# A change to a kernel

A Trainium2 kernel in Tile for eight cores. Each change is traced through the code before it is run; then its result is given, and at the end why.

## The inputs

From the reference program:

~~~python
kernel_name = 'mk_macaron_d1_jaxref_r8_84b541'
_drawn_inputs = setup_float32
def setup_float32(seed: int=0):
    np.random.seed(seed)
    _w = jnp.asarray
    def _L0_attn_setup():
        import jax, jax.numpy as jnp
        import numpy as np
        B, T, C = (64, 32, 128)
        N_HEAD, HEAD_SIZE, KV_RANK = (16, 64, 128)
        BLOCK_SIZE = 32
        key = jax.random.key(0)
        ks = jax.random.split(key, 5)
        HD = N_HEAD * HEAD_SIZE
        def init(k, shape):
            fan_in = shape[0]
            bound = 1.0 / np.sqrt(fan_in)
            return jax.random.uniform(k, shape, jnp.float32, -bound, bound)
        return {'x': jax.random.normal(ks[0], (B, T, C), jnp.float32), 'w_kv_down': init(ks[1], (C, KV_RANK)), 'w_kv_up': init(ks[2], (KV_RANK, 2 * HD)), 'w_q': init(ks[3], (C, HD)), 'w_out': init(ks[4], (HD, C))}
    _L0_attn_in = _L0_attn_setup()
    def _L0_ffn_setup():
        import jax, jax.numpy as jnp
        import numpy as np
        import math
        MAX_NORM = 0.95
        CURVATURE = 1.0
        TOP_K = 2
        EPS = 1e-07
        def _project_to_ball(x):
            norm = jnp.clip(jnp.linalg.norm(x, axis=-1, keepdims=True), EPS, None)
            scale = jnp.where(norm > MAX_NORM, MAX_NORM / norm, jnp.ones_like(norm))
            return x * scale
        key = jax.random.key(0)
        ks = jax.random.split(key, 8)
        B, N, D, E, F = (2, 256, 128, 8, 512)
        x = jax.random.normal(ks[0], (B, N, D), dtype=jnp.float32)
        c = jax.random.normal(ks[1], (E, D), dtype=jnp.float32)
        centroids = c / jnp.linalg.norm(c, axis=-1, keepdims=True) * 0.5
        Wp = jax.random.normal(ks[2], (D, D), dtype=jnp.float32) * 0.02
        bp = jnp.zeros((D,), dtype=jnp.float32)
        W1 = jax.random.normal(ks[3], (E, D, F), dtype=jnp.float32) * 0.02
        b1 = jnp.zeros((E, F), dtype=jnp.float32)
        W2 = jax.random.normal(ks[4], (E, F, D), dtype=jnp.float32) * 0.02
        b2 = jnp.zeros((E, D), dtype=jnp.float32)
        return {'x': x, 'centroids': centroids, 'Wp': Wp, 'bp': bp, 'W1': W1, 'b1': b1, 'W2': W2, 'b2': b2}
    _L0_ffn_in = _L0_ffn_setup()
    _d = {'L0_attn_x': _L0_attn_in['x'], 'L0_attn_w_kv_down': _L0_attn_in['w_kv_down'], 'L0_attn_w_kv_up': _L0_attn_in['w_kv_up'], 'L0_attn_w_q': _L0_attn_in['w_q'], 'L0_attn_w_out': _L0_attn_in['w_out'], 'L0_ffn_centroids': _L0_ffn_in['centroids'], 'L0_ffn_Wp': _L0_ffn_in['Wp'], 'L0_ffn_bp': _L0_ffn_in['bp'], 'L0_ffn_W1': _L0_ffn_in['W1'], 'L0_ffn_b1': _L0_ffn_in['b1'], 'L0_ffn_W2': _L0_ffn_in['W2'], 'L0_ffn_b2': _L0_ffn_in['b2']}
    _x0 = _d['L0_attn_x']
    _d['L0_attn_x'] = jax.random.normal(jax.random.fold_in(jax.random.key(0), 1), (16, 256, 128), dtype=_x0.dtype)
    del _x0
    return _d
def setup_float32(seed=0):
    import zlib
    import numpy as np
    out = dict(_drawn_inputs(seed))
    spreads = {'L0_ffn_bp': (0.0, 0.1), 'L0_ffn_b1': (0.0, 0.44), 'L0_ffn_b2': (0.0, 0.1)}
    factors = {'L0_attn_w_q': 7.938}
    for name, (base, spread) in spreads.items():
        noise = np.random.default_rng([zlib.crc32(name.encode()), seed]).standard_normal(out[name].shape)
        drawn = base * np.exp(spread * noise) if base else spread * noise
        out[name] = jnp.asarray(drawn.astype(out[name].dtype))
    for name, factor in factors.items():
        out[name] = (out[name] * factor).astype(out[name].dtype)
    return out
def setup_inputs():
    return {k: jnp.asarray(v).astype(jnp.bfloat16) for k, v in setup_float32(0).items()}
~~~

## The kernel

This version passes the check below.

~~~python
from concourse import mybir, bass
AF = mybir.ActivationFunctionType
ALU = mybir.AluOpType
AX = mybir.AxisListType
BF = mybir.dt.bfloat16
F32 = mybir.dt.float32
NEG = -1.0e30
def input_shard_spec():
    return {"L0_attn_x": (("core_a", "core_b", "hbm"), None, None)}
def kernel(tc, ins, outs):
    nc = tc.nc
    x = ins["L0_attn_x"]
    out = outs[0]
    PSUM = bass.MemoryType.PSUM
    with (
        tc.tile_pool(name="const", bufs=1) as C,
        tc.tile_pool(name="work", bufs=2) as W,
        tc.tile_pool(name="hid", bufs=16) as H,
        tc.tile_pool(name="pbig", bufs=2, space=PSUM) as PB,
        tc.tile_pool(name="psml", bufs=2, space=PSUM) as PS,
        tc.tile_pool(name="py", bufs=1, space=PSUM) as PY,
        tc.tile_pool(name="pgat", bufs=1, space=PSUM) as PG,
    ):
        xin = [C.tile([128, 2, 128], BF, name=f"xin{b}") for b in range(2)]
        w1r = C.tile([128, 8, 512], BF, name="w1r")
        w1p = C.tile([128, 8, 128, 4], BF, name="w1p")
        w2 = C.tile([128, 8, 4, 128], BF, name="w2")
        wp_raw = C.tile([128, 128], BF, name="wp_raw")
        wpg = C.tile([128, 136], BF, name="wpg")
        cen = C.tile([8, 128], BF, name="cen")
        b2 = C.tile([8, 128], BF, name="b2")
        wkd = C.tile([128, 128], BF, name="wkd")
        wku = C.tile([128, 2048], BF, name="wku")
        wq = C.tile([128, 1024], BF, name="wq")
        wo = C.tile([128, 8, 128], BF, name="wo")
        def ld_x(b):
            nc.sync.dma_start(
                xin[b][:].rearrange("p c d -> p (c d)"),
                x[b].rearrange("(p c) d -> p (c d)", c=2),
            )
        def ld_w1(e):
            nc.sync.dma_start(
                w1r[:, e : e + 2, :], ins["L0_ffn_W1"][e : e + 2].rearrange("e d f -> d e f")
            )
        def ld_w2(e):
            nc.sync.dma_start(
                w2[:, e : e + 2].rearrange("p e c d -> p e (c d)"),
                ins["L0_ffn_W2"][e : e + 2].rearrange("e (p c) d -> p e (c d)", c=4),
            )
        ld_x(0)
        ld_x(1)
        nc.sync.dma_start(wp_raw[:], ins["L0_ffn_Wp"][:, :])
        nc.sync.dma_start(cen[:], ins["L0_ffn_centroids"][:, :])
        nc.sync.dma_start(
            w1p[127:128].rearrange("o e p c -> o e (p c)"),
            ins["L0_ffn_b1"][:, :].unsqueeze(0),
        )
        nc.sync.dma_start(wpg[127:128, 0:128], ins["L0_ffn_bp"][:].unsqueeze(0))
        ld_w1(0)
        ld_w2(0)
        ld_w1(2)
        nc.sync.dma_start(b2[:], ins["L0_ffn_b2"][:, :])
        ld_w2(2)
        ld_w1(4)
        ld_w2(4)
        ld_w1(6)
        ld_w2(6)
        nc.sync.dma_start(wkd[:], ins["L0_attn_w_kv_down"][:, :])
        nc.sync.dma_start(wq[:], ins["L0_attn_w_q"][:, :])
        nc.sync.dma_start(wku[:], ins["L0_attn_w_kv_up"][:, :])
        nc.sync.dma_start(wo[:], ins["L0_attn_w_out"].rearrange("(j p) c -> p j c", p=128))
        warm = C.tile([128, 1], F32, name="warm")
        mhalf = C.tile([128, 4], F32, name="mhalf")
        phalf = C.tile([128, 4, 2], F32, name="phalf")
        ident = C.tile([128, 128], BF, name="ident")
        nident = C.tile([128, 128], BF, name="nident")
        fold = C.tile([128, 128], BF, name="fold")
        identf = C.tile([8, 8], F32, name="identf")
        cmask = C.tile([128, 4, 128], BF, name="cmask")
        onesf = C.tile([8, 128], F32, name="onesf")
        nc.vector.memset(warm[:], 0.0)
        nc.scalar.activation(warm[:], warm[:], AF.Gelu)
        nc.vector.memset(mhalf[:], -0.5)
        nc.vector.memset(phalf[:], 0.5)
        nc.vector.memset(ident[:], 1.0)
        nc.vector.memset(onesf[:], 1.0)
        nc.vector.memset(cmask[:], 0.0)
        xn1 = [C.tile([128, 2, 128], BF, name=f"xn1_{i}") for i in range(4)]
        for i in range(4):
            nc.vector.memset(xn1[i][:, :, 127:128], 1.0)
        vaug = [C.tile([128, 2, 16, 65], BF, name=f"vaug{b}") for b in range(2)]
        for b in range(2):
            nc.vector.memset(vaug[b][:, :, :, 64:65], 1.0)
        nc.gpsimd.affine_select(
            out=ident[:], in_=ident[:], pattern=[[-1, 128]], compare_op=ALU.is_equal,
            fill=0.0, base=0, channel_multiplier=1,
        )
        nc.gpsimd.affine_select(
            out=fold[:], in_=ident[:], pattern=[[0, 128]], compare_op=ALU.is_ge,
            fill=-1.0, base=126, channel_multiplier=-1,
        )
        nc.vector.tensor_scalar(nident[:], ident[:], -1.0, None, ALU.mult)
        nc.vector.tensor_copy(identf[:], ident[0:8, 0:8])
        def make_mask():
            nc.gpsimd.affine_select(
                out=cmask[:], in_=cmask[:], pattern=[[0, 4], [-1, 128]], compare_op=ALU.is_ge,
                fill=NEG, base=0, channel_multiplier=1,
            )
        def layernorm(xt, dst, width, tag):
            st = W.tile([128, 2, 6], F32, name=f"lnst{tag}", tag="lnst")
            mv = W.tile([128, 2, 2], F32, name=f"lnmv{tag}", tag="lnmv")
            rs = W.tile([128, 2], F32, name=f"lnrs{tag}", tag="lnrs")
            for c in range(2):
                nc.vector.bn_stats(st[:, c, :], xt[:, c, :])
            for c in range(2):
                nc.vector.bn_aggr(mv[:, c, :], st[:, c, :])
            nc.vector.tensor_scalar(rs[:], mv[:, :, 1], 1e-5, None, ALU.add)
            nc.gpsimd.tensor_tensor(rs[:], rs[:], mhalf[:, 0:2], ALU.pow)
            for c in range(2):
                nc.vector.tensor_scalar(
                    dst[:, c, 0:width], xt[:, c, 0:width], mv[:, c, 0:1], rs[:, c : c + 1],
                    ALU.subtract, ALU.mult,
                )
        def transpose_xn(src, dst_view, tag):
            pt = PG.tile([128, 2, 128], BF, name=f"pt{tag}", tag="g")
            for c in range(2):
                nc.tensor.transpose(pt[:, c, :], src[:, c, :], ident[:])
            nc.vector.tensor_copy(dst_view, pt[:])
        def prep_w1(e):
            ps = PS.tile([128, 512], F32, name=f"pw{e}", tag="s")
            nc.tensor.matmul(ps[:], fold[:], w1r[:, e, :], start=True, stop=True)
            dst = w1p[0:127, e].rearrange("d p c -> d (p c)")
            if e % 2 == 0:
                nc.scalar.copy(dst, ps[0:127, :])
            else:
                nc.vector.tensor_copy(dst, ps[0:127, :])
        cn2r = C.tile([128, 8], F32, name="cn2r")
        omc = C.tile([128, 8], F32, name="omc")
        def prep_gate():
            pw = PG.tile([128, 128], F32, name="pwp", tag="g")
            nc.tensor.matmul(pw[:], fold[:], wp_raw[:], start=True, stop=True)
            nc.vector.tensor_copy(wpg[0:127, 0:128], pw[0:127, :])
            st = W.tile([8, 6], F32, name="cst")
            mv = W.tile([8, 2], F32, name="cmv")
            sc = W.tile([8, 4], F32, name="csc")
            cp = W.tile([8, 128], BF, name="cp")
            dg = W.tile([8, 8], F32, name="cdg")
            nc.vector.bn_stats(st[:], cen[:])
            nc.vector.bn_aggr(mv[:], st[:])
            nc.vector.scalar_tensor_tensor(
                sc[:, 0:1], mv[:, 0:1], mv[:, 0:1], mv[:, 1:2], ALU.mult, ALU.add
            )
            nc.vector.tensor_scalar(sc[:, 0:1], sc[:, 0:1], 128.0, 1e-14, ALU.mult, ALU.max)
            nc.gpsimd.tensor_tensor(sc[:, 1:2], sc[:, 0:1], mhalf[0:8, 0:1], ALU.pow)
            nc.vector.tensor_scalar(sc[:, 2:3], sc[:, 0:1], 0.95 * 0.95, 0.99, ALU.min, ALU.min)
            nc.vector.tensor_scalar(dg[:], identf[:], sc[:, 2:3], None, ALU.mult)
            pn = PG.tile([128, 8], F32, name="pn", tag="g")
            nc.tensor.matmul(pn[:], onesf[:], dg[:], start=True, stop=True)
            nc.vector.tensor_copy(cn2r[:], pn[:])
            nc.vector.tensor_scalar(omc[:], cn2r[:], -1.0, 1.0, ALU.mult, ALU.add)
            nc.vector.tensor_scalar(sc[:, 1:2], sc[:, 1:2], 0.95, 1.0, ALU.mult, ALU.min)
            nc.vector.tensor_scalar(cp[:], cen[:], sc[:, 1:2], -2.0, ALU.mult, ALU.mult)
            pc = PS.tile([128, 8], BF, name="pc", tag="s")
            nc.tensor.transpose(pc[:], cp[:], ident[0:8, 0:8])
            cTb = W.tile([128, 8], BF, name="cTb")
            nc.vector.tensor_copy(cTb[:], pc[:])
            pwt = PG.tile([128, 128], BF, name="pwt", tag="g")
            nc.tensor.transpose(pwt[:], wpg[:, 0:128], ident[:])
            wpt = W.tile([128, 128], BF, name="wpt")
            nc.vector.tensor_copy(wpt[:], pwt[:])
            pg = PG.tile([128, 8], F32, name="pgm", tag="g")
            nc.tensor.matmul(pg[:], wpt[:], cTb[:], start=True, stop=True)
            nc.vector.tensor_copy(wpg[:, 128:136], pg[:])
        def gate(xnTs, tag):
            n = 2 * len(xnTs)
            dots = W.tile([128, n, 8], F32, name=f"gd{tag}", tag=f"gd{n}")
            g1 = W.tile([128, 8, n], F32, name=f"g1{tag}", tag=f"g1{n}")
            g8 = W.tile([128, 5, n, 8], F32, name=f"g8{tag}", tag=f"g8{n}")
            g2 = W.tile([128, 4, n, 2], F32, name=f"g2{tag}", tag=f"g2{n}")
            v = W.tile([128, n, 8], F32, name=f"gv{tag}", tag=f"gv{n}")
            comb = W.tile([128, n, 8], BF, name=f"comb{tag}", tag=f"comb{n}")
            combT = W.tile([8, n, 128], BF, name=f"combT{tag}", tag=f"combT{n}")
            V, G = nc.vector, nc.gpsimd
            n2, sc, xs, dx = g1[:, 0], g1[:, 1], g1[:, 2], g1[:, 3]
            for i, xnT in enumerate(xnTs):
                pg = PG.tile([128, 2, 256], F32, name=f"pg{tag}{i}", tag="g")
                for c in range(2):
                    nc.tensor.matmul(
                        pg[:, c, 0:136], xnT[:, c * 128 : (c + 1) * 128], wpg[:],
                        start=True, stop=True,
                    )
                for c in range(2):
                    junk = W.tile([128, 128], BF, name=f"gj{tag}{i}{c}", tag="gj")
                    nc.scalar.activation(
                        junk[:], pg[:, c, 0:128], AF.Square,
                        accum_out=n2[:, 2 * i + c : 2 * i + c + 1],
                    )
                V.tensor_copy(dots[:, 2 * i : 2 * i + 2, :], pg[:, :, 128:136])
            V.tensor_scalar(g1[:, 4], n2, 1e-14, None, ALU.max)
            G.tensor_tensor(sc, g1[:, 4], mhalf[:, 0:n], ALU.pow)
            V.tensor_scalar(xs, n2, 0.95 * 0.95, 0.99, ALU.min, ALU.min)
            V.tensor_scalar(dx, xs, -1.0, 1.0, ALU.mult, ALU.add)
            for c in range(n):
                V.tensor_scalar(g8[:, 0, c], omc[:], dx[:, c : c + 1], 1e-7, ALU.mult, ALU.add)
            V.reciprocal(g8[:, 1], g8[:, 0])
            for c in range(n):
                V.tensor_scalar(g8[:, 2, c], cn2r[:], xs[:, c : c + 1], None, ALU.add)
            V.tensor_scalar(g8[:, 1], g8[:, 1], -2.0, None, ALU.mult)
            V.tensor_scalar(sc, sc, 0.95, 1.0, ALU.mult, ALU.min)
            for c in range(n):
                V.scalar_tensor_tensor(
                    g8[:, 3, c], dots[:, c], sc[:, c : c + 1], g8[:, 2, c], ALU.mult, ALU.add
                )
            na = g8[:, 4]
            V.scalar_tensor_tensor(na, g8[:, 3], 0.0, g8[:, 1], ALU.max, ALU.mult)
            for c in range(n):
                V.max(v[:, c, :], na[:, c, :])
            rho = g2[:, 0]
            V.tensor_scalar(rho, v[:, :, 0:2], -1.0, 1e-7, ALU.mult, ALU.max)
            V.scalar_tensor_tensor(g2[:, 1], rho, 2.0, rho, ALU.add, ALU.mult)
            G.tensor_tensor(g2[:, 2], g2[:, 1], phalf[:, 0:n, :], ALU.pow)
            V.scalar_tensor_tensor(g2[:, 3], rho, 1.0, g2[:, 2], ALU.add, ALU.add)
            rat, wa, wb, dw = g1[:, 4], g1[:, 5], g1[:, 6], g1[:, 7]
            V.reciprocal(rat, g2[:, 3, :, 1])
            V.tensor_tensor(rat, rat, g2[:, 3, :, 0], ALU.mult)
            V.tensor_scalar(wa, rat, 1.0, 2.0, ALU.add, ALU.mult)
            V.reciprocal(wa, wa)
            V.tensor_tensor(wb, rat, wa, ALU.mult)
            V.tensor_tensor(dw, wa, wb, ALU.subtract)
            bc8 = lambda t: t.unsqueeze(2).broadcast_to([128, n, 8])
            V.tensor_tensor(g8[:, 2], na, bc8(v[:, :, 1]), ALU.is_ge)
            V.tensor_tensor(g8[:, 3], na, bc8(v[:, :, 0]), ALU.is_ge)
            V.tensor_tensor(g8[:, 2], g8[:, 2], bc8(wb), ALU.mult)
            V.tensor_tensor(g8[:, 3], g8[:, 3], bc8(dw), ALU.mult)
            V.tensor_tensor(comb[:], g8[:, 2], g8[:, 3], ALU.add)
            pc = PG.tile([8, n, 128], BF, name=f"pcb{tag}", tag="g")
            for c in range(n):
                nc.tensor.transpose(pc[:, c, :], comb[:, c, :], ident[:])
            V.tensor_copy(combT[:], pc[:])
            return [(comb[:, 2 * i : 2 * i + 2], combT[:, 2 * i : 2 * i + 2]) for i in range(n // 2)]
        def ffn_up(xnT, hs, tag, prep=False):
            for e in range(8):
                if prep:
                    prep_w1(e)
                ph = PB.tile([128, 4, 256], F32, name=f"ph{tag}{e}", tag="b")
                for c in range(4):
                    nc.tensor.matmul(ph[:, c, :], w1p[:, e, :, c], xnT[:], start=True, stop=True)
                h = H.tile([128, 4, 256], BF, name=f"h{tag}{e}", tag="h")
                nc.scalar.activation(h[:], ph[:], AF.Gelu)
                hs.append(h)
                yield
        def ffn_down(hs, comb, combT, xres, dst, tag):
            scs = []
            for e in range(1, 8, 2):
                py = PS.tile([128, 2, 2, 128], F32, name=f"py{tag}{e}", tag="s")
                for i in range(2):
                    for c in range(2):
                        for k in range(4):
                            nc.tensor.matmul(
                                py[:, i, c, :], hs[e - 1 + i][:, k, c * 128 : (c + 1) * 128],
                                w2[:, e - 1 + i, k, :], start=(k == 0), stop=(k == 3),
                            )
                sc = W.tile([128, 2, 2, 128], BF, name=f"sc{tag}{e}", tag="sc", bufs=4)
                cb = comb.rearrange("p c e -> p e c")[:, e - 1 : e + 1, :]
                nc.vector.tensor_tensor(
                    sc[:], py[:], cb.unsqueeze(3).broadcast_to([128, 2, 2, 128]), ALU.mult
                )
                scs.append(sc)
                yield
            po = PG.tile([128, 2, 128], F32, name=f"po{tag}", tag="g")
            for i in range(8):
                nc.tensor.matmul(
                    po[:].rearrange("p c d -> p (c d)"), ident[:],
                    scs[i // 2][:, i % 2].rearrange("p c d -> p (c d)"),
                    start=(i == 0), stop=False, skip_group_check=True,
                )
            for c in range(2):
                nc.tensor.matmul(
                    po[:, c, :], combT[:, c, :], b2[:], start=False, stop=(c == 1),
                    skip_group_check=True,
                )
            nc.vector.tensor_tensor(dst[:], po[:], xres[:], ALU.add)
        def head(g, t, i):
            h = 8 * g + 2 * i + t
            return slice(64 * t, 64 * t + 64), h // 2, h
        def attn_pre(b, x1, st):
            xn = W.tile([128, 2, 128], BF, name=f"xa{b}", tag="xa")
            layernorm(x1, xn, 128, f"a{b}")
            xT = W.tile([128, 256], BF, name=f"xaT{b}", tag="xaT")
            transpose_xn(xn, xT[:].rearrange("d (p c) -> d c p", c=2), f"a{b}")
            yield
            pl = PG.tile([128, 256], F32, name=f"pl{b}", tag="g")
            nc.tensor.matmul(pl[:], wkd[:], xT[:], start=True, stop=True)
            lat = W.tile([128, 256], BF, name=f"lat{b}", tag="lat")
            nc.vector.tensor_copy(lat[:], pl[:])
            qT = W.tile([128, 8, 256], BF, name=f"qT{b}", tag="qT")
            kT = W.tile([128, 8, 256], BF, name=f"kT{b}", tag="kT")
            va = vaug[b]
            m = W.tile([128, 2, 16], BF, name=f"m{b}", tag="m")
            st.update(qT=qT, kT=kT, va=va, m=m)
            yield
            def qk(j):
                pq = PS.tile([128, 2, 256], F32, name=f"pq{b}{j}", tag="s")
                for i in range(2):
                    nc.tensor.matmul(
                        pq[:, i, :], wq[:, (j + i) * 128 : (j + i + 1) * 128], xT[:],
                        start=True, stop=True,
                    )
                nc.vector.tensor_copy(qT[:, j : j + 2, :], pq[:])
                pk = PS.tile([128, 2, 256], F32, name=f"pk{b}{j}", tag="s")
                for i in range(2):
                    nc.tensor.matmul(
                        pk[:, i, :], wku[:, (j + i) * 128 : (j + i + 1) * 128], lat[:],
                        start=True, stop=True,
                    )
                nc.scalar.copy(kT[:, j : j + 2, :], pk[:])
            def vproj(kc, i):
                pv = PS.tile([128, 512], F32, name=f"pv{b}{kc}{i}", tag="s")
                nc.tensor.matmul(
                    pv[:], lat[:, kc * 128 : (kc + 1) * 128],
                    wku[:, 1024 + i * 512 : 1024 + (i + 1) * 512], start=True, stop=True,
                )
                nc.scalar.copy(
                    va[:, kc, i * 8 : (i + 1) * 8, 0:64], pv[:].rearrange("p (h d) -> p h d", d=64)
                )
            def smax(g, t):
                s0 = 8 * g + 4 * t
                p0 = PS.tile([128, 4, 128], F32, name=f"p0{b}{g}{t}", tag="s")
                nc.tensor.matmul(
                    p0[:], ident[:], cmask[:], start=True, stop=False, skip_group_check=True
                )
                for i in range(4):
                    r, j, _ = head(g, t, i)
                    nc.tensor.matmul(
                        p0[:, i, :], qT[r, j, 0:128], kT[r, j, 0:128], start=False,
                        stop=(i == 3), skip_group_check=True,
                    )
                nc.vector.tensor_reduce(m[:, 0, s0 : s0 + 4], p0[:], AX.X, ALU.max)
                yield
                for u in range(2):
                    p1 = PS.tile([128, 2, 256], F32, name=f"p1{b}{g}{t}{u}", tag="s")
                    nc.tensor.matmul(
                        p1[:, :, 128:256], ident[:], cmask[:, 0:2, :], start=True, stop=False,
                        skip_group_check=True,
                    )
                    for i in range(2):
                        r, j, _ = head(g, t, 2 * u + i)
                        nc.tensor.matmul(
                            p1[:, i, :], qT[r, j, 128:256], kT[r, j, :], start=False,
                            stop=(i == 1), skip_group_check=True,
                        )
                    s1 = s0 + 2 * u
                    nc.vector.tensor_reduce(m[:, 1, s1 : s1 + 2], p1[:], AX.X, ALU.max)
                    yield
            for g in range(2):
                qk(4 * g)
                yield
                qk(4 * g + 2)
                yield
                for t in range(2):
                    yield from smax(g, t)
                for kc in range(2):
                    vproj(kc, g)
                    yield
        def attn_main(b, st, x1, dst):
            qT, kT, va, m = st["qT"], st["kT"], st["va"], st["m"]
            def mb(qc, slot):
                return m[:, qc, slot : slot + 1].broadcast_to([128, 128])
            y = W.tile([128, 2, 8, 2, 64], BF, name=f"y{b}", tag="y")
            yT = W.tile([128, 8, 256], BF, name=f"yT{b}", tag="yT")
            for g in range(2):
                pts = {}
                for t in (2, 0, 1):
                    ps = PB.tile([128, 1024], F32, name=f"st{b}{g}{t}", tag="b")
                    pT = H.tile([128, 1024], BF, name=f"pT{b}{g}{t}", tag="pT", bufs=6)
                    nh = 8 if t == 2 else 4
                    psv = ps[:].rearrange("k (h q) -> k h q", h=nh)
                    pv = pT[:].rearrange("k (h q) -> k h q", h=nh)
                    if t < 2:
                        for i in range(4):
                            r, j, _ = head(g, t, i)
                            nc.tensor.matmul(
                                psv[:, i, :], kT[r, j, 0:128], qT[r, j, :],
                                start=(i % 2 == 0), stop=False, skip_group_check=True,
                            )
                        for i in range(4):
                            for qc in range(2):
                                nc.tensor.matmul(
                                    psv[:, i, qc * 128 : (qc + 1) * 128],
                                    mb(qc, 8 * g + 4 * t + i), nident[:],
                                    start=False, stop=(i % 2 == 1 and qc == 1), skip_group_check=True,
                                )
                    else:
                        for i in range(8):
                            r, j, _ = head(g, i // 4, i % 4)
                            nc.tensor.matmul(
                                psv[:, i, :], kT[r, j, 128:256], qT[r, j, 128:256],
                                start=(i % 4 == 0), stop=False, skip_group_check=True,
                            )
                        for i in range(8):
                            nc.tensor.matmul(
                                psv[:, i, :], mb(1, 8 * g + i), nident[:], start=False,
                                stop=(i % 4 == 3), skip_group_check=True,
                            )
                    nc.scalar.activation(pT[:], ps[:], AF.Exp, scale=0.125)
                    nc.gpsimd.affine_select(
                        out=pv[:, :, 0:128], in_=pv[:, :, 0:128], pattern=[[0, nh], [1, 128]],
                        compare_op=ALU.is_ge, fill=0.0, base=0, channel_multiplier=-1,
                    )
                    pts[t] = pv
                    yield
                for t in range(2):
                    for qc in range(2):
                        py = PY.tile([128, 4, 65], F32, name=f"yp{b}{g}{t}{qc}", tag="y")
                        for i in range(4):
                            h = head(g, t, i)[2]
                            nc.tensor.matmul(
                                py[:, i, :], pts[t][:, i, qc * 128 : (qc + 1) * 128], va[:, 0, h, :],
                                start=True, stop=(qc == 0),
                            )
                            if qc == 1:
                                nc.tensor.matmul(
                                    py[:, i, :], pts[2][:, 4 * t + i, :], va[:, 1, h, :],
                                    start=False, stop=True,
                                )
                        rc = W.tile([128, 4], F32, name=f"rc{b}{g}{t}{qc}", tag="rc", bufs=4)
                        nc.vector.reciprocal(rc[:], py[:, :, 64])
                        nc.vector.tensor_tensor(
                            y[:, qc, 4 * g : 4 * g + 4, t, :], py[:, :, 0:64],
                            rc[:].unsqueeze(2).broadcast_to([128, 4, 64]), ALU.mult,
                        )
                        yield
                pt = PY.tile([128, 4, 2, 128], BF, name=f"pyt{b}{g}", tag="y")
                for j in range(4):
                    for qc in range(2):
                        nc.tensor.transpose(
                            pt[:, j, qc, :], y[:, qc, 4 * g + j].rearrange("q h d -> q (h d)"), ident[:]
                        )
                nc.vector.tensor_copy(
                    yT[:, 4 * g : 4 * g + 4, :].rearrange("d j q -> d (j q)"),
                    pt[:].rearrange("d j c q -> d (j c q)"),
                )
                yield
            pa = PY.tile([128, 2, 128], F32, name=f"pa{b}", tag="y")
            yv = yT[:].rearrange("d j (p c) -> d j c p", c=2)
            for c in range(2):
                for j in range(8):
                    nc.tensor.matmul(
                        pa[:, c, :], yv[:, j, c, :], wo[:, j, :], start=(j == 0), stop=(j == 7)
                    )
            nc.vector.tensor_tensor(dst[:], pa[:], x1[:], ALU.add)
            yield
        x1 = [C.tile([128, 2, 128], F32, name=f"x1_{b}") for b in range(2)]
        x2 = [C.tile([128, 2, 128], F32, name=f"x2_{b}") for b in range(2)]
        fin = [C.tile([128, 2, 128], BF, name=f"fin{b}") for b in range(2)]
        every = [C.tile([128, 8, 2, 128], BF, name=f"every{b}") for b in range(2)]
        def ffn_in(i, xsrc):
            layernorm(xsrc, xn1[i], 127, f"f{i}")
            xnT = C.tile([128, 256], BF, name=f"xnT{i}")
            transpose_xn(xn1[i], xnT[:].rearrange("d (c p) -> d c p", c=2), f"f{i}")
            return xnT
        def gather(b):
            with tc.collective(
                replica_groups=[list(range(8))], shared_outs=[every[b][:]], sems=1
            ) as cc:
                (recv,) = cc.sems
                cc.remote_dma_broadcast_einops(
                    every[b][:].rearrange("p r c d -> p r (c d)"),
                    fin[b][:].rearrange("p c d -> p (c d)"),
                    remote_sem=recv, repeat="R p f -> S p R f",
                )
                cc.wait_inc(recv, 16, acquire=[every[b][:]])
            nc.sync.dma_start(
                out=out.rearrange("(r b) (p c) d -> b p r (c d)", b=2, c=2)[b],
                in_=every[b][:].rearrange("p r c d -> p r (c d)"),
            )
        def run(*gens):
            gens = list(gens)
            while gens:
                for g in list(gens):
                    try:
                        next(g)
                    except StopIteration:
                        gens.remove(g)
        def then(*gens):
            for g in gens:
                yield from g
        def ffn2(i, xsrc, dst):
            xT = ffn_in(i, xsrc)
            yield
            (g,) = gate([xT], f"f{i}_")
            yield
            hs = []
            yield from ffn_up(xT, hs, f"f{i}_")
            yield from ffn_down(hs, *g, xsrc, dst, f"f{i}_")
        h0, h1, s0, s1 = [], [], {}, {}
        xT0 = ffn_in(0, xin[0])
        xT1 = ffn_in(1, xin[1])
        make_mask()
        up0 = ffn_up(xT0, h0, "f0_", prep=True)
        next(up0)
        prep_gate()
        g0, g1 = gate([xT0, xT1], "f0_")
        run(up0)
        up1 = ffn_up(xT1, h1, "f1_")
        run(up1, ffn_down(h0, *g0, xin[0], x1[0], "f0_"))
        run(attn_pre(0, x1[0], s0), ffn_down(h1, *g1, xin[1], x1[1], "f1_"))
        run(attn_main(0, s0, x1[0], x2[0]), attn_pre(1, x1[1], s1))
        run(attn_main(1, s1, x1[1], x2[1]), ffn2(2, x2[0], fin[0]))
        gather(0)
        run(ffn2(3, x2[1], fin[1]))
        gather(1)
~~~

## The check

Each version is built for the chip and then run in the instruction-level simulator with its race detector on. The run must end, and the outputs must be finite and agree with the reference within bounds. A version can fail by a data race, a semaphore race, a deadlock, NaN or inf, wrong values, a read of memory that it has not written, or a refusal by the build. The simulator fills memory that was never written with NaN and refuses most reads of bytes that still belong to an earlier tile. Tile gives a tile its slot at its first write; tiles of one tag take their slots in the order in which the code first writes them, while other ready work may be reordered; a deadlock over slots is found when the kernel is built.

## Change 1, to the kernel above

~~~diff
--- before.py
+++ after.py
@@ -17,8 +17,7 @@
         tc.tile_pool(name="work", bufs=2) as W,
         tc.tile_pool(name="hid", bufs=16) as H,
         tc.tile_pool(name="pbig", bufs=2, space=PSUM) as PB,
-        tc.tile_pool(name="psml", bufs=2, space=PSUM) as PS,
-        tc.tile_pool(name="py", bufs=1, space=PSUM) as PY,
+        tc.tile_pool(name="psml", bufs=3, space=PSUM) as PS,
         tc.tile_pool(name="pgat", bufs=1, space=PSUM) as PG,
     ):
         xin = [C.tile([128, 2, 128], BF, name=f"xin{b}") for b in range(2)]
@@ -73,7 +72,6 @@
         mhalf = C.tile([128, 4], F32, name="mhalf")
         phalf = C.tile([128, 4, 2], F32, name="phalf")
         ident = C.tile([128, 128], BF, name="ident")
-        nident = C.tile([128, 128], BF, name="nident")
         fold = C.tile([128, 128], BF, name="fold")
         identf = C.tile([8, 8], F32, name="identf")
         cmask = C.tile([128, 4, 128], BF, name="cmask")
@@ -89,8 +87,8 @@
         for i in range(4):
             nc.vector.memset(xn1[i][:, :, 127:128], 1.0)
         vaug = [C.tile([128, 2, 16, 65], BF, name=f"vaug{b}") for b in range(2)]
-        for b in range(2):
-            nc.vector.memset(vaug[b][:, :, :, 64:65], 1.0)
+        q2 = [C.tile([128, 16, 256], BF, name=f"q2_{b}") for b in range(2)]
+        k2 = [C.tile([128, 16, 256], BF, name=f"k2_{b}") for b in range(2)]
         nc.gpsimd.affine_select(
             out=ident[:], in_=ident[:], pattern=[[-1, 128]], compare_op=ALU.is_equal,
             fill=0.0, base=0, channel_multiplier=1,
@@ -99,13 +97,17 @@
             out=fold[:], in_=ident[:], pattern=[[0, 128]], compare_op=ALU.is_ge,
             fill=-1.0, base=126, channel_multiplier=-1,
         )
-        nc.vector.tensor_scalar(nident[:], ident[:], -1.0, None, ALU.mult)
         nc.vector.tensor_copy(identf[:], ident[0:8, 0:8])
         def make_mask():
             nc.gpsimd.affine_select(
                 out=cmask[:], in_=cmask[:], pattern=[[0, 4], [-1, 128]], compare_op=ALU.is_ge,
                 fill=NEG, base=0, channel_multiplier=1,
             )
+            for b in range(2):
+                nc.gpsimd.memset(vaug[b][:, :, :, 64:65], 1.0)
+                nc.gpsimd.memset(q2[b][64:128], 0.0)
+                nc.gpsimd.memset(k2[b][64:128], 0.0)
+                nc.gpsimd.memset(k2[b][64:65], 1.0)
         def layernorm(xt, dst, width, tag):
             st = W.tile([128, 2, 6], F32, name=f"lnst{tag}", tag="lnst")
             mv = W.tile([128, 2, 2], F32, name=f"lnmv{tag}", tag="lnmv")
@@ -238,19 +240,31 @@
                 nc.tensor.transpose(pc[:, c, :], comb[:, c, :], ident[:])
             V.tensor_copy(combT[:], pc[:])
             return [(comb[:, 2 * i : 2 * i + 2], combT[:, 2 * i : 2 * i + 2]) for i in range(n // 2)]
+        gelus, ups = {}, {}
         def ffn_up(xnT, hs, tag, prep=False):
             for e in range(8):
                 if prep:
                     prep_w1(e)
                 ph = PB.tile([128, 4, 256], F32, name=f"ph{tag}{e}", tag="b")
                 for c in range(4):
-                    nc.tensor.matmul(ph[:, c, :], w1p[:, e, :, c], xnT[:], start=True, stop=True)
+                    mm = nc.tensor.matmul(
+                        ph[:, c, :], w1p[:, e, :, c], xnT[:], start=True, stop=True
+                    )
+                    ups.setdefault(tag, []).append(mm)
                 h = H.tile([128, 4, 256], BF, name=f"h{tag}{e}", tag="h")
-                nc.scalar.activation(h[:], ph[:], AF.Gelu)
+                act = nc.scalar.activation(h[:], ph[:], AF.Gelu)
+                gelus.setdefault(tag, []).append(act)
                 hs.append(h)
                 yield
-        def ffn_down(hs, comb, combT, xres, dst, tag):
+        def ffn_down(hs, comb, combT, xres, dst, tag, on_pe=False):
+            cb = comb.rearrange("p c e -> p e c")
+            pb = PG.tile([128, 2, 128], F32, name=f"pb{tag}", tag="g")
+            for c in range(2):
+                nc.tensor.matmul(pb[:, c, :], combT[:, c, :], b2[:], start=True, stop=True)
+            base = W.tile([128, 2, 128], F32, name=f"base{tag}", tag="base")
+            nc.vector.tensor_tensor(base[:], pb[:], xres[:], ALU.add)
             scs = []
+            acc = None
             for e in range(1, 8, 2):
                 py = PS.tile([128, 2, 2, 128], F32, name=f"py{tag}{e}", tag="s")
                 for i in range(2):
@@ -260,29 +274,30 @@
                                 py[:, i, c, :], hs[e - 1 + i][:, k, c * 128 : (c + 1) * 128],
                                 w2[:, e - 1 + i, k, :], start=(k == 0), stop=(k == 3),
                             )
-                sc = W.tile([128, 2, 2, 128], BF, name=f"sc{tag}{e}", tag="sc", bufs=4)
-                cb = comb.rearrange("p c e -> p e c")[:, e - 1 : e + 1, :]
+                sc = W.tile([128, 2, 2, 128], BF, name=f"sc{tag}{e}", tag="sc", bufs=6)
                 nc.vector.tensor_tensor(
-                    sc[:], py[:], cb.unsqueeze(3).broadcast_to([128, 2, 2, 128]), ALU.mult
+                    sc[:], py[:],
+                    cb[:, e - 1 : e + 1, :].unsqueeze(3).broadcast_to([128, 2, 2, 128]), ALU.mult,
                 )
                 scs.append(sc)
-                yield
-            po = PG.tile([128, 2, 128], F32, name=f"po{tag}", tag="g")
-            for i in range(8):
-                nc.tensor.matmul(
-                    po[:].rearrange("p c d -> p (c d)"), ident[:],
-                    scs[i // 2][:, i % 2].rearrange("p c d -> p (c d)"),
-                    start=(i == 0), stop=False, skip_group_check=True,
-                )
-            for c in range(2):
-                nc.tensor.matmul(
-                    po[:, c, :], combT[:, c, :], b2[:], start=False, stop=(c == 1),
-                    skip_group_check=True,
-                )
-            nc.vector.tensor_tensor(dst[:], po[:], xres[:], ALU.add)
-        def head(g, t, i):
-            h = 8 * g + 2 * i + t
-            return slice(64 * t, 64 * t + 64), h // 2, h
+                if not on_pe and e > 1:
+                    new = W.tile([128, 2, 2, 128], F32, name=f"acc{tag}{e}", tag="acc", bufs=3)
+                    nc.gpsimd.tensor_tensor(new[:], (scs[0] if acc is None else acc)[:], sc[:], ALU.add)
+                    acc = new
+                yield
+            if on_pe:
+                po = PG.tile([128, 2, 128], F32, name=f"po{tag}", tag="g")
+                for i in range(8):
+                    nc.tensor.matmul(
+                        po[:].rearrange("p c d -> p (c d)"), ident[:],
+                        scs[i // 2][:, i % 2].rearrange("p c d -> p (c d)"),
+                        start=(i == 0), stop=(i == 7),
+                    )
+                nc.vector.tensor_tensor(dst[:], po[:], base[:], ALU.add)
+            else:
+                nc.vector.tensor_tensor(base[:], base[:], acc[:, 0], ALU.add)
+                nc.vector.tensor_tensor(dst[:], base[:], acc[:, 1], ALU.add)
+            yield
         def attn_pre(b, x1, st):
             xn = W.tile([128, 2, 128], BF, name=f"xa{b}", tag="xa")
             layernorm(x1, xn, 128, f"a{b}")
@@ -297,7 +312,6 @@
             kT = W.tile([128, 8, 256], BF, name=f"kT{b}", tag="kT")
             va = vaug[b]
             m = W.tile([128, 2, 16], BF, name=f"m{b}", tag="m")
-            st.update(qT=qT, kT=kT, va=va, m=m)
             yield
             def qk(j):
                 pq = PS.tile([128, 2, 256], F32, name=f"pq{b}{j}", tag="s")
@@ -325,15 +339,15 @@
                 )
             def smax(g, t):
                 s0 = 8 * g + 4 * t
+                r = slice(64 * t, 64 * t + 64)
                 p0 = PS.tile([128, 4, 128], F32, name=f"p0{b}{g}{t}", tag="s")
                 nc.tensor.matmul(
                     p0[:], ident[:], cmask[:], start=True, stop=False, skip_group_check=True
                 )
                 for i in range(4):
-                    r, j, _ = head(g, t, i)
-                    nc.tensor.matmul(
-                        p0[:, i, :], qT[r, j, 0:128], kT[r, j, 0:128], start=False,
-                        stop=(i == 3), skip_group_check=True,
+                    nc.tensor.matmul(
+                        p0[:, i, :], qT[r, 4 * g + i, 0:128], kT[r, 4 * g + i, 0:128],
+                        start=False, stop=(i == 3), skip_group_check=True,
                     )
                 nc.vector.tensor_reduce(m[:, 0, s0 : s0 + 4], p0[:], AX.X, ALU.max)
                 yield
@@ -344,7 +358,7 @@
                         skip_group_check=True,
                     )
                     for i in range(2):
-                        r, j, _ = head(g, t, 2 * u + i)
+                        j = 4 * g + 2 * u + i
                         nc.tensor.matmul(
                             p1[:, i, :], qT[r, j, 128:256], kT[r, j, :], start=False,
                             stop=(i == 1), skip_group_check=True,
@@ -356,16 +370,28 @@
                 qk(4 * g)
                 yield
                 qk(4 * g + 2)
+                for t in range(2):
+                    sl = slice(8 * g + 4 * t, 8 * g + 4 * t + 4)
+                    r = slice(64 * t, 64 * t + 64)
+                    nc.sync.dma_start(q2[b][0:64, sl, :], qT[r, 4 * g : 4 * g + 4, :])
+                    nc.sync.dma_start(k2[b][0:64, sl, :], kT[r, 4 * g : 4 * g + 4, :])
                 yield
                 for t in range(2):
                     yield from smax(g, t)
+                pm = PG.tile([8, 2, 128], BF, name=f"pm{b}{g}", tag="g")
+                for qc in range(2):
+                    nc.tensor.transpose(pm[:, qc, :], m[:, qc, 8 * g : 8 * g + 8], ident[:])
+                mT = W.tile([8, 256], BF, name=f"mT{b}{g}", tag="mT")
+                nc.vector.tensor_scalar(
+                    mT[:], pm[:].rearrange("s c q -> s (c q)"), -1.0, None, ALU.mult
+                )
+                nc.sync.dma_start(q2[b][64:65, 8 * g : 8 * g + 8, :], mT[:])
                 for kc in range(2):
                     vproj(kc, g)
                     yield
-        def attn_main(b, st, x1, dst):
-            qT, kT, va, m = st["qT"], st["kT"], st["va"], st["m"]
-            def mb(qc, slot):
-                return m[:, qc, slot : slot + 1].broadcast_to([128, 128])
+        exps, sts = {}, {}
+        def attn_main(b, x1, dst):
+            va = vaug[b]
             y = W.tile([128, 2, 8, 2, 64], BF, name=f"y{b}", tag="y")
             yT = W.tile([128, 8, 256], BF, name=f"yT{b}", tag="yT")
             for g in range(2):
@@ -376,33 +402,16 @@
                     nh = 8 if t == 2 else 4
                     psv = ps[:].rearrange("k (h q) -> k h q", h=nh)
                     pv = pT[:].rearrange("k (h q) -> k h q", h=nh)
-                    if t < 2:
-                        for i in range(4):
-                            r, j, _ = head(g, t, i)
-                            nc.tensor.matmul(
-                                psv[:, i, :], kT[r, j, 0:128], qT[r, j, :],
-                                start=(i % 2 == 0), stop=False, skip_group_check=True,
-                            )
-                        for i in range(4):
-                            for qc in range(2):
-                                nc.tensor.matmul(
-                                    psv[:, i, qc * 128 : (qc + 1) * 128],
-                                    mb(qc, 8 * g + 4 * t + i), nident[:],
-                                    start=False, stop=(i % 2 == 1 and qc == 1), skip_group_check=True,
-                                )
-                    else:
-                        for i in range(8):
-                            r, j, _ = head(g, i // 4, i % 4)
-                            nc.tensor.matmul(
-                                psv[:, i, :], kT[r, j, 128:256], qT[r, j, 128:256],
-                                start=(i % 4 == 0), stop=False, skip_group_check=True,
-                            )
-                        for i in range(8):
-                            nc.tensor.matmul(
-                                psv[:, i, :], mb(1, 8 * g + i), nident[:], start=False,
-                                stop=(i % 4 == 3), skip_group_check=True,
-                            )
-                    nc.scalar.activation(pT[:], ps[:], AF.Exp, scale=0.125)
+                    for i in range(nh):
+                        s = 8 * g + (i if t == 2 else 4 * t + i)
+                        ks, qs = (slice(128, 256),) * 2 if t == 2 else (slice(0, 128), slice(0, 256))
+                        mm = nc.tensor.matmul(
+                            psv[:, i, :], k2[b][:, s, ks], q2[b][:, s, qs], start=True, stop=True
+                        )
+                        sts.setdefault(b, []).append(mm)
+                    exps.setdefault(b, []).append(
+                        nc.scalar.activation(pT[:], ps[:], AF.Exp, scale=0.125)
+                    )
                     nc.gpsimd.affine_select(
                         out=pv[:, :, 0:128], in_=pv[:, :, 0:128], pattern=[[0, nh], [1, 128]],
                         compare_op=ALU.is_ge, fill=0.0, base=0, channel_multiplier=-1,
@@ -411,9 +420,9 @@
                     yield
                 for t in range(2):
                     for qc in range(2):
-                        py = PY.tile([128, 4, 65], F32, name=f"yp{b}{g}{t}{qc}", tag="y")
+                        py = PG.tile([128, 4, 65], F32, name=f"yp{b}{g}{t}{qc}", tag="g")
                         for i in range(4):
-                            h = head(g, t, i)[2]
+                            h = 8 * g + 2 * i + t
                             nc.tensor.matmul(
                                 py[:, i, :], pts[t][:, i, qc * 128 : (qc + 1) * 128], va[:, 0, h, :],
                                 start=True, stop=(qc == 0),
@@ -430,7 +439,7 @@
                             rc[:].unsqueeze(2).broadcast_to([128, 4, 64]), ALU.mult,
                         )
                         yield
-                pt = PY.tile([128, 4, 2, 128], BF, name=f"pyt{b}{g}", tag="y")
+                pt = PG.tile([128, 4, 2, 128], BF, name=f"pyt{b}{g}", tag="g")
                 for j in range(4):
                     for qc in range(2):
                         nc.tensor.transpose(
@@ -441,7 +450,7 @@
                     pt[:].rearrange("d j c q -> d (j c q)"),
                 )
                 yield
-            pa = PY.tile([128, 2, 128], F32, name=f"pa{b}", tag="y")
+            pa = PG.tile([128, 2, 128], F32, name=f"pa{b}", tag="g")
             yv = yT[:].rearrange("d j (p c) -> d j c p", c=2)
             for c in range(2):
                 for j in range(8):
@@ -485,28 +494,46 @@
         def then(*gens):
             for g in gens:
                 yield from g
-        def ffn2(i, xsrc, dst):
+        def after(second, first):
+            tc.add_manual_dep(
+                second.ins, first.ins.name,
+                mybir.DependencyInfo(mybir.DependencyClass.NoSync, mybir.DependencyReason.DATA),
+                reason="one activation table at a time",
+            )
+        def take(gen, n):
+            for _ in range(n):
+                if next(gen, gen) is gen:
+                    return
+                yield
+        def ffn2_in(i, xsrc, st):
             xT = ffn_in(i, xsrc)
             yield
             (g,) = gate([xT], f"f{i}_")
+            st.update(xT=xT, g=g, hs=[])
             yield
-            hs = []
-            yield from ffn_up(xT, hs, f"f{i}_")
-            yield from ffn_down(hs, *g, xsrc, dst, f"f{i}_")
-        h0, h1, s0, s1 = [], [], {}, {}
+        h0, h1, f2, f3 = [], [], {}, {}
         xT0 = ffn_in(0, xin[0])
         xT1 = ffn_in(1, xin[1])
-        make_mask()
         up0 = ffn_up(xT0, h0, "f0_", prep=True)
         next(up0)
         prep_gate()
         g0, g1 = gate([xT0, xT1], "f0_")
+        make_mask()
         run(up0)
         up1 = ffn_up(xT1, h1, "f1_")
         run(up1, ffn_down(h0, *g0, xin[0], x1[0], "f0_"))
-        run(attn_pre(0, x1[0], s0), ffn_down(h1, *g1, xin[1], x1[1], "f1_"))
-        run(attn_main(0, s0, x1[0], x2[0]), attn_pre(1, x1[1], s1))
-        run(attn_main(1, s1, x1[1], x2[1]), ffn2(2, x2[0], fin[0]))
+        run(attn_pre(0, x1[0], None), ffn_down(h1, *g1, xin[1], x1[1], "f1_"))
+        pre1 = attn_pre(1, x1[1], None)
+        run(attn_main(0, x1[0], x2[0]), take(pre1, 10))
+        run(ffn2_in(2, x2[0], f2), take(pre1, 2))
+        run(ffn_up(f2["xT"], f2["hs"], "f2_"), pre1)
+        main1 = attn_main(1, x1[1], x2[1])
+        run(main1, ffn_down(f2["hs"], *f2["g"], x2[0], fin[0], "f2_"))
+        run(ffn2_in(3, x2[1], f3))
         gather(0)
-        run(ffn2(3, x2[1], fin[1]))
+        run(ffn_up(f3["xT"], f3["hs"], "f3_"))
+        run(ffn_down(f3["hs"], *f3["g"], x2[1], fin[1], "f3_", on_pe=True))
+        after(exps[0][0], gelus["f1_"][-1])
+        after(gelus["f2_"][0], exps[0][-1])
+        after(exps[1][0], gelus["f2_"][-1])
         gather(1)
~~~

### Trace

1. Hunks in diff order.
 - Pools: `psml` goes from 2 to 3 buffers and `py` is removed.
 - `nident` goes. `q2` and `k2`, `[128,16,256]` BF, two each, are added. The `vaug` ones memset moves to `nc.gpsimd` inside `make_mask`, which also fills rows 64:128 of `q2`/`k2`.
 - `ffn_up` records its matmuls and Gelus.
 - `ffn_down` computes `pb`/`base` first, sums on GpSimd in `acc`, or on TensorE with `on_pe`; `sc` gets 6 buffers.
 - `head` goes; `smax` indexes directly.
 - `attn_pre` copies q/k into `q2`/`k2` by DMA and transposes `m` into `mT`, then row 64.
 - `attn_main` uses one matmul per head slot; its `yp`, `pyt` and `pa` tiles move to tag `g`.
 - The driver uses `take`, `ffn2_in` and three manual edges.

2. PSUM space. `ph` and `st` tiles are 4 KiB, two banks, times 2 buffers: 4 banks. `psml` takes 3 and `pgat` 1. The total is 8 of 8. All former `PY.tile` calls (`yp`, `pyt`, `pa`) are replaced, so no dangling name remains.

3. SBUF space, per partition. Const: 35,088 for inputs and weights, about 2,150 small, 2,048 `xn1`, 8,320 `vaug`, 32,768 for `q2`/`k2`, and about 15,400 for `x1`, `x2`, `fin`, `every`, `xnT`, giving about 95,800. Hid: 16×2,048 + 6×2,048 = 45,056. Work: `qT`, `kT`, `y`, `yT` and the smaller attention tiles about 36,000; `sc` 6,144, `acc` 6,144, `base` 2,048; gate tiles and others about 10,000. The sum is near 201,000 against about 212,992 usable, a margin above 5 KiB.

4. Could the single `g` slot deadlock? By this tag's slot alone, the manual edges left aside, a cycle needs a `g` tile whose last read lies after the next `g` tile's first write. `pb`: two matmuls, then `nc.vector.tensor_tensor(base[:], pb[:], ...)` with no yield. `pm`: two transposes and the `mT` write, no yield. `yp`: matmuls, reciprocal, multiply, then yield. `pyt`, `pa`, `po`: read before the yield. `gate` reads each `pg` within its loop trip. Interleaving happens only at yields, so no `g` tile is open across one.

5. Other tags under interleaving. `py`, `p0`, `p1`, `pq`, `pk`, `pv` on `s` are all consumed before a yield. `acc` has 3 buffers: e=3 writes acc3 from `scs[0]`, e=5 reads acc3 and writes acc5, e=7 reads acc5 and writes acc7. Two live tiles suffice. `sc` needs at most 4 with `on_pe`. `base` is open through one `ffn_down`, and no two `ffn_down` generators run together. `h`: f2's eight tiles reuse h0's slots, all read before `run(attn_pre(0...` begins. `pT`: 3 per g, 6 buffers. None blocks.

6. Arithmetic of `ffn_down`. `sc` is `[p, expert, chunk, d]`; `cb` viewed `p e c` and sliced `e-1:e+1` broadcasts over d. After e=7 `acc` is the sum of four pairs; `acc[:,0]` and `acc[:,1]` are added to `base`, which already holds b2 term plus residual. All eight experts are counted once. The `on_pe` path adds 8 identity matmuls, start on i=0, stop on i=7, then `base`. The two `pb` groups share a bank, but each is a single start/stop matmul; the Trainium skill's PSUM page says a start clears bits, not data, so the first half survives. GpSimd operands `acc`, `scs`, `new` are all SBUF, as that engine requires.

7. Slot mapping. Old head h = 8g+2i+t had j = h//2 = 4g+i and rows 64t. The DMA puts `qT[r, 4g:4g+4]` in slots 8g+4t..+3. For g=1, t=1, i=2: j=6, slot 14; `attn_main` for t=1 uses s = 8+4+2 = 14, and for t=2 i=6 gives s=14, with `pts[2][:, 4*t+i]` index 6. `va` uses h = 8g+2i+t as before. `smax` writes `m` at 8g+4t+i. These agree.

8. Contraction rows. Rows 0:64 carry k·q. Row 64 is `k2`=1 times `q2`=−m. Rows 65:128 are zero from the memsets. Is every byte written before `attn_main` reads K=128? Rows 64:128 come from `make_mask`, called before any `attn_pre`; rows 0:64 get all 16 slots over g=0,1 and t=0,1; row 64 gets 8 slots per g. The second `k2[b][64:65]` memset overlaps the first; Tile tracks that write-after-write. Closed. The value −m is bf16 as before, so exp arguments are unchanged up to rounding.

9. `pm` is `[8,2,128]` BF from `m[:, qc, 8g:8g+8]`; the transpose of `[128,8]` by `ident` gives `[8,128]`, the shape used in `gate`. Destination columns are `(c q)`, natural query order, as `qT` is. Then `nc.sync.dma_start(q2[b][64:65, 8g:8g+8, :], mT[:])`: destination `[1,8,256]`, source `[8,256]`. Both hold 2,048 elements in the same order, slot outermost, and the destination's later dims stay within partition 64 (slot step 256, inside the row). The ranks differ, unlike the `unsqueeze(0)` loads. The printed lines do not show a shape check in the builder, so a doubt remains but no fault.

10. `psv` matmuls. For t<2 each output is 256 F32, two per bank; for t=2, 128 F32, four per bank. Each is a start-and-stop matmul, so the lost accumulation of shared open groups cannot arise.

11. Is `pre1` finished before `main1`? It is taken for 10 yields, then 2, then run to its end beside `ffn_up` f2. `next(gen, gen) is gen` ends cleanly. `main1` is traced afterwards, so all of `q2[1]`, `k2[1]`, `vaug[1]` precede it. `fin[0]` and `fin[1]` precede their gathers.

12. Manual edges. Each second instruction (`exps[0][0]`, `gelus["f2_"][0]`, `exps[1][0]`) is traced after its first, and both sit on ScalarE. As the edge runs from the later to the earlier, which is how the language describes it for ordering helpers, all point backward in code order and add no cycle with slot order. ScalarE is a strict FIFO per the skill's TensorE page, so NoSync suffices.

13. Moved `make_mask`: `cmask` has its vector memset earlier and is first read in `smax`, after the move. `nident` and `st` have no remaining reader.

14. Forecast: no certain fault is found. The riskiest new access is the full 128-row read of `q2`/`k2`, closed by the `make_mask` memsets and the row DMAs; the rank mismatch in the `mT` DMA is the residual doubt. The version should pass.

Verdict before the run: it passes the check (chance of passing: 80 in 100).

### Result

The version passed the check.

## Why change 1 passed

A near version deadlocked:

~~~text
concourse.bass_interp.DeadlockException: Deadlock detected!
Core 0, ins I-1254, InstMatmult from kernel.py::247 deadlocked waiting for instruction I-1408, InstMatmult from kernel.py::404 to start in instruction I-1254
Core 0, ins I-1255, InstMatmult from kernel.py::247 deadlocked waiting for instruction I-1254, InstMatmult from kernel.py::247 to start in instruction I-1255
Core 0, ins I-1256, InstMatmult from kernel.py::247 deadlocked waiting for instruction I-1254, InstMatmult from kernel.py::247 to start in instruction I-1256
Core 0, ins I-1259, InstActivation from kernel.py::252 deadlocked waiting for instruction I-1255, InstMatmult from kernel.py::247 to complete in instruction I-1259
[cut]
~~~

From that version to this one (the hunks that bear on the fault; 11 others are left out):

~~~diff
--- before.py
+++ after.py
@@ -238,5 +241,5 @@
             V.tensor_copy(combT[:], pc[:])
             return [(comb[:, 2 * i : 2 * i + 2], combT[:, 2 * i : 2 * i + 2]) for i in range(n // 2)]
-        last_exp, gelus, ups, last_st = [None], {}, {}, [None]
+        gelus, ups = {}, {}
         def ffn_up(xnT, hs, tag, prep=False):
             for e in range(8):
@@ -248,8 +251,8 @@
                         ph[:, c, :], w1p[:, e, :, c], xnT[:], start=True, stop=True
                     )
-                    ups.setdefault(tag, mm)
+                    ups.setdefault(tag, []).append(mm)
                 h = H.tile([128, 4, 256], BF, name=f"h{tag}{e}", tag="h")
                 act = nc.scalar.activation(h[:], ph[:], AF.Gelu)
-                gelus.setdefault(tag, act)
+                gelus.setdefault(tag, []).append(act)
                 hs.append(h)
                 yield
@@ -392,32 +403,14 @@
                     psv = ps[:].rearrange("k (h q) -> k h q", h=nh)
                     pv = pT[:].rearrange("k (h q) -> k h q", h=nh)
-                    if t < 2:
-                        for i in range(4):
-                            for qc in range(2):
-                                nc.tensor.matmul(
-                                    psv[:, i, qc * 128 : (qc + 1) * 128],
-                                    mb(qc, 8 * g + 4 * t + i), nident[:],
-                                    start=(i % 2 == 0 and qc == 0), stop=False, skip_group_check=True,
-                                )
-                        for i in range(4):
-                            r, j, _ = head(g, t, i)
-                            mm = nc.tensor.matmul(
-                                psv[:, i, :], kT[r, j, 0:128], qT[r, j, :],
-                                start=False, stop=(i % 2 == 1), skip_group_check=True,
-                            )
-                    else:
-                        for i in range(8):
-                            nc.tensor.matmul(
-                                psv[:, i, :], mb(1, 8 * g + i), nident[:], start=(i % 4 == 0),
-                                stop=False, skip_group_check=True,
-                            )
-                        for i in range(8):
-                            r, j, _ = head(g, i // 4, i % 4)
-                            mm = nc.tensor.matmul(
-                                psv[:, i, :], kT[r, j, 128:256], qT[r, j, 128:256],
-                                start=False, stop=(i % 4 == 3), skip_group_check=True,
-                            )
-                    last_st[0] = mm
-                    last_exp[0] = nc.scalar.activation(pT[:], ps[:], AF.Exp, scale=0.125)
+                    for i in range(nh):
+                        s = 8 * g + (i if t == 2 else 4 * t + i)
+                        ks, qs = (slice(128, 256),) * 2 if t == 2 else (slice(0, 128), slice(0, 256))
+                        mm = nc.tensor.matmul(
+                            psv[:, i, :], k2[b][:, s, ks], q2[b][:, s, qs], start=True, stop=True
+                        )
+                        sts.setdefault(b, []).append(mm)
+                    exps.setdefault(b, []).append(
+                        nc.scalar.activation(pT[:], ps[:], AF.Exp, scale=0.125)
+                    )
                     nc.gpsimd.affine_select(
                         out=pv[:, :, 0:128], in_=pv[:, :, 0:128], pattern=[[0, nh], [1, 128]],
@@ -502,33 +495,45 @@
             for g in gens:
                 yield from g
-        def ffn2(i, xsrc, dst):
+        def after(second, first):
+            tc.add_manual_dep(
+                second.ins, first.ins.name,
+                mybir.DependencyInfo(mybir.DependencyClass.NoSync, mybir.DependencyReason.DATA),
+                reason="one activation table at a time",
+            )
+        def take(gen, n):
+            for _ in range(n):
+                if next(gen, gen) is gen:
+                    return
+                yield
+        def ffn2_in(i, xsrc, st):
             xT = ffn_in(i, xsrc)
             yield
             (g,) = gate([xT], f"f{i}_")
+            st.update(xT=xT, g=g, hs=[])
             yield
-            hs = []
-            yield from ffn_up(xT, hs, f"f{i}_")
-            yield from ffn_down(hs, *g, xsrc, dst, f"f{i}_", on_pe=(i == 3))
-        h0, h1, s0, s1 = [], [], {}, {}
+        h0, h1, f2, f3 = [], [], {}, {}
         xT0 = ffn_in(0, xin[0])
         xT1 = ffn_in(1, xin[1])
-        make_mask()
         up0 = ffn_up(xT0, h0, "f0_", prep=True)
         next(up0)
         prep_gate()
         g0, g1 = gate([xT0, xT1], "f0_")
+        make_mask()
         run(up0)
         up1 = ffn_up(xT1, h1, "f1_")
         run(up1, ffn_down(h0, *g0, xin[0], x1[0], "f0_"))
-        run(attn_pre(0, x1[0], s0), ffn_down(h1, *g1, xin[1], x1[1], "f1_"))
-        run(attn_main(0, s0, x1[0], x2[0]), attn_pre(1, x1[1], s1))
-        run(attn_main(1, s1, x1[1], x2[1]), ffn2(2, x2[0], fin[0]))
-        for a, b in ((gelus["f2_"], last_exp[0]), (ups["f2_"], last_st[0])):
-            tc.add_manual_dep(
-                a.ins, b.ins.name,
-                mybir.DependencyInfo(mybir.DependencyClass.NoSync, mybir.DependencyReason.DATA),
-                reason="one activation table at a time",
-            )
+        run(attn_pre(0, x1[0], None), ffn_down(h1, *g1, xin[1], x1[1], "f1_"))
+        pre1 = attn_pre(1, x1[1], None)
+        run(attn_main(0, x1[0], x2[0]), take(pre1, 10))
+        run(ffn2_in(2, x2[0], f2), take(pre1, 2))
+        run(ffn_up(f2["xT"], f2["hs"], "f2_"), pre1)
+        main1 = attn_main(1, x1[1], x2[1])
+        run(main1, ffn_down(f2["hs"], *f2["g"], x2[0], fin[0], "f2_"))
+        run(ffn2_in(3, x2[1], f3))
         gather(0)
-        run(ffn2(3, x2[1], fin[1]))
+        run(ffn_up(f3["xT"], f3["hs"], "f3_"))
+        run(ffn_down(f3["hs"], *f3["g"], x2[1], fin[1], "f3_", on_pe=True))
+        after(exps[0][0], gelus["f1_"][-1])
+        after(gelus["f2_"][0], exps[0][-1])
+        after(exps[1][0], gelus["f2_"][-1])
         gather(1)
~~~

The easiest place to break was the ordering edges between Exp, Gelu and their matmuls.

In the near version, `(ups["f2_"], last_st[0])` made the first f2 up-projection matmul wait for the last score matmul. Yet `run(attn_main(1, ...), ffn2(2, ...))` wrote all eight f2 `ph` tiles before the last `st` tile: `ph` 0 on trip 3, `ph` 7 on trip 10, that `st` on trip 11. Both use tag "b" with two slots, taken in first-write order, so that `st` gets its slot only after all eight `ph` tiles have had theirs, and those slots the f2 Gelus free. The other edge, `(gelus["f2_"], last_exp[0])`, closes the same cycle: it holds the first f2 Gelu behind the last Exp, which reads that `st`.

The message fits. By the hunk headers, line 247 of the near version is the up-projection matmul in `ffn_up`, line 252 its Gelu, and line 404 the score matmul of the `t < 2` arm, which the last `st` tile takes. I-1254 waits for I-1408 to start, as the edge on `ups["f2_"]` asks. I-1255 and I-1256 wait for I-1254, and activation I-1259 waits for I-1255. The rest is cut.

Here `run(ffn_up(f2["xT"], ...), pre1)` finishes before `main1` is run. The three `after` edges join only ScalarE activations, each to one written earlier in the code. The rule, from code and message together: an added edge must not oppose the first-write order of a shared tag.

On a chip. No chip run of this version is shown, and a pass in the simulator leaves that open.

The trace in hindsight. The forecast was right. Step 12 decided it: each second activation is written after its first, so "all point backward in code order". Step 11 supplies the ordering it needs, with `pre1` run out and `main1` last. Recounted: eight PSUM banks, about 201,000 SBUF bytes, slot 14 for the sample head, and 22 yields in `attn_pre`, of which 10, 2 and the rest are consumed. The doubt left open in step 9, over the `[1,8,256]` destination against the `[8,256]` source, rested on unseen builder behaviour; the pass settles that the build and the simulator accept it and the values agree.

To carry over. When a change adds manual ordering edges among instructions whose tiles share a tag with few slots, list the tiles in first-write order and check that no edge makes an earlier tile's first writer wait on a later tile's writer or reader, or an earlier tile's reader wait on those of a later tile that gets its slot only after that reader has freed one.
